# A change to a kernel

A Trainium2 kernel in raw Bass. Each change is traced through the code before it is run; then its result is given, and at the end why.

## The inputs

From the reference program:

~~~python
kernel_name = 'mk_flamingo_gated_d4_seqx_r8_c46f9c'
~~~

The reference program's inputs, by name, type and shape:

~~~text
x: float32 [8, 256, 128]
ctx_1024: float32 [8, 256, 128]
mask_BxS2_ik0: int32 [8, 256]
g_xattn: float32 [4]
g_ffn: float32 [4]
L0_xattn_Wq: float32 [128, 128]
L0_xattn_bq: float32 [128]
L0_xattn_Wk: float32 [128, 128]
L0_xattn_bk: float32 [128]
L0_xattn_Wv: float32 [128, 128]
L0_xattn_bv: float32 [128]
L0_xattn_Wo: float32 [128, 128]
L0_xattn_bo: float32 [128]
L0_ffn_base_w: float32 [128, 128]
L0_ffn_base_b: float32 [128]
L0_ffn_lora_A: float32 [8, 128, 16]
L0_ffn_lora_B: float32 [8, 16, 128]
L0_ffn_router_w: float32 [8, 128]
L0_ffn_router_b: float32 [8]
L1_xattn_Wq: float32 [128, 128]
L1_xattn_Wk: float32 [128, 128]
L1_xattn_Wv: float32 [128, 128]
L1_xattn_bv: float32 [128]
L1_xattn_Wo: float32 [128, 128]
L1_xattn_bo: float32 [128]
L1_ffn_router_w: float32 [64, 128]
L1_ffn_e_bias: float32 [64]
L1_ffn_Wg: float32 [64, 128, 64]
L1_ffn_Wu: float32 [64, 128, 64]
L1_ffn_Wd: float32 [64, 64, 128]
L1_ffn_SWg: float32 [128, 128]
L1_ffn_SWu: float32 [128, 128]
L1_ffn_SWd: float32 [128, 128]
L2_xattn_w_q: float32 [128, 128]
L2_xattn_w_k: float32 [128, 128]
L2_xattn_w_v: float32 [128, 128]
L2_xattn_w_o: float32 [128, 128]
L2_ffn_router_w: float32 [128, 14]
L2_ffn_w1: float32 [14, 128, 256]
L2_ffn_b1: float32 [14, 256]
L2_ffn_w2: float32 [14, 256, 128]
L2_ffn_b2: float32 [14, 128]
L3_xattn_Wq: float32 [128, 128]
L3_xattn_Wk: float32 [128, 128]
L3_xattn_Wv: float32 [128, 128]
L3_xattn_Wo: float32 [128, 128]
L3_xattn_bq: float32 [128]
L3_xattn_bk: float32 [128]
L3_xattn_bv: float32 [128]
L3_xattn_bo: float32 [128]
L3_ffn_q_w: float32 [128, 128]
L3_ffn_q_b: float32 [128]
L3_ffn_k_w: float32 [128, 64]
L3_ffn_k_b: float32 [64]
L3_ffn_v_w: float32 [128, 64]
L3_ffn_v_b: float32 [64]
L3_ffn_o_w: float32 [128, 128]
L3_ffn_o_b: float32 [128]
L3_ffn_router_w: float32 [128, 8]
L3_ffn_router_b: float32 [8]
L3_ffn_w1: float32 [8, 128, 256]
L3_ffn_b1: float32 [8, 256]
L3_ffn_w2: float32 [8, 256, 128]
L3_ffn_b2: float32 [8, 128]
~~~

## The kernel

This version passes the check below. Parts that the changes do not touch are left out, as marked.

~~~python
from contextlib import ExitStack
import concourse.bass as bass
from concourse import mybir
F32 = mybir.dt.float32
F16 = mybir.dt.float16
BF16 = mybir.dt.bfloat16
I32 = mybir.dt.int32
ACT = mybir.ActivationFunctionType
ALU = mybir.AluOpType
AX = mybir.AxisListType
P = 128
B, S, D = 8, 256, 128
T = B * S
NT = T // P
CH = 512
NC = T // CH
H, DH = 16, 8
EPS = 1e-5
BIG = float(2.0 ** 100)
# ... lines 20 to 32 left out
MOE = [
    dict(E=8, J=1, f=ACT.Identity),
    dict(E=64, J=32, f=ACT.Silu),
    dict(E=14, J=28, f=ACT.Gelu),
    dict(E=8, J=16, f=ACT.Gelu),
# ... lines 38 to 42 left out
W_OFF, n = {}, 0
for _l in range(5):
    for _k in "qkvo":
        W_OFF[_k, _l] = n
        n += D
for _k in ("base", "loraA", "loraB"):
    W_OFF[_k] = n
# ... lines 50 to 53 left out
W_N = n
# ... lines 55 to 72 left out
for _k, _w in (("base", D), (("r", 0), 8), (("r", 3), 8), ("ebias", 64), ("g", 8)):
    R_OFF[_k] = n
    n += _w
R_N = n
# ... lines 77 to 85 stand in the diff
        def sb(name, shape, dt=F32):
            return ctx.enter_context(nc.sbuf_tensor(name, shape, dt))
        def sem(name):
# ... lines 89 to 95 stand in the diff
        xh = ao[:].bitcast(F16).rearrange("p (a t) -> p a t", a=2)
        wp = sb("wp", [P, W_N])
        wf = sb("wf", [P, WF])
        cols = sb("cols", [P, C_N])
        rows = sb("rows", [P, R_N])
        b2 = sb("b2", [28, 2, D])
        b2h = sb("b2h", [28, 2, 2, D], F16)
        ident = sb("ident", [P, P])
        identh = sb("identh", [P, P], F16)
        maskq = sb("maskq", [P, 2, 3, P], BF16)
        place = sb("place", [P, 2, P], BF16)
        sel = sb("sel", [P, 2 * T], F16)
        before = sb("before", [P, P], F16)
# ... lines 109 to 115 stand in the diff
        V = sb("V", [P, NT, H, VW])
        stats = sb("stats", [P, NT, 6])
        mom = sb("mom", [P, 6, NT])
        rstd = sb("rstd", [P, NT])
        neghalf = sb("neghalf", [P, NT])
        top = sb("top", [P, NT, 8])
        small = sb("small", [P, 4, NT, 8])
        coefT = sb("coefT", [P, T], F16)
        biasrow = coefT[0:H, :]
        Qs = sb("Qs", [P, 4, 4, S], F16)
        Ks = sb("Ks", [P, 4, 4, S], F16)
# ... lines 127 to 131 left out
        work = sb("work", [P, 5248])
        kf = work[:, 0:2048].rearrange("p (k c) -> p k c", k=4)
        parts = work[:, 2048:4096].bitcast(F16).rearrange("p (k a c) -> p k a c", k=4, a=2)
        prob = work[:, 0:4096].rearrange("p (r c) -> p r c", r=8)
        outT = work[:, 4096:5120].rearrange("p (k c) -> p k c", k=2)
        maskf = work[:, 0:1536].rearrange("p (two c m k) -> p two c m k", two=2, c=2, m=3)
        placef = work[:, 1536:2048].rearrange("p (two c k) -> p two c k", two=2, c=2)
        rt = work[:, 0:4096].rearrange("p (r t e) -> p r t e", r=4, t=NT)
        coef = work[:, 4224:5248].bitcast(F16).rearrange("p (t e) -> p t e", t=NT)
        hid = work[:, 0:2048].rearrange("p (r k c) -> p r k c", r=2, k=2)
        hparts = work[:, 2048:4096].bitcast(F16).rearrange("p (r k c) -> p r k c", r=4, k=2)
        yT = work[:, 4096:4608]
# ... lines 144 to 150 stand in the diff
        crows_late = Ks[:].rearrange("p b a t -> p (b a t)").bitcast(F32)[0:64, :].rearrange("p (c k) -> p c k", c=NC)
        weighted_ring = Ks[:].rearrange("p b a t -> p (b a t)").bitcast(F32).rearrange("p (k c) -> p k c", k=4)
# ... lines 153 to 162 stand in the diff
        for l in range(4):
            attention_stage(nc, st, sem, l, dr)
            if l == 3:
                attention_stage(nc, st, sem, 4, dr)
            if l == 2:
                sorted_stage(nc, st, sem, dr)
                continue
            route_stage(nc, st, sem, l, dr)
# ... lines 171 to 180 left out
class StageSemaphores:
    COUNT = 44
# ... lines 183 to 190 left out
    def next_stage(self):
        for s in self.open:
            self.nc.release_semaphore(s)
        last = range(self.first[self.turn], self.first[self.turn] + self.COUNT)
# ... lines 195 to 202 left out
def bc(ap, shape):
    return ap.to_broadcast(shape)
def setup_stage(nc, st, dr, sem):
    ps, x, wp, cols, rows, b2 = (st[k] for k in ("ps", "x", "wp", "cols", "rows", "b2"))
    ao, ctxT, ident, work, xnT = st["ao"], st["ctxT"], st["ident"], st["work"], st["xnT"]
# ... lines 208 to 221 left out
    with nc.Block() as block:
        @block.sync
        def _(sp):
            sp.dma_start(ao[:].rearrange("p (t d) -> p t d", d=D),
                         dr["ctx"].rearrange("b (t p) d -> p (b t) d", p=P)).then_inc(s_ctx, 16)
            sp.dma_start(ident[:], dr["ident"]).then_inc(s_ctx, 16)
            sp.dma_start(maskrow, dr["mask"].rearrange("b (o s) -> o (b s)", o=1)).then_inc(s_keys, 16)
            sp.dma_start(mask16, dr["mask"].rearrange("b (t p) -> (b t) p", p=P)).then_inc(s_keys, 16)
            sp.dma_start(x[:].rearrange("p (t d) -> p t d", d=D),
                         dr["x"].rearrange("b (t p) d -> p (b t) d", p=P)).then_inc(s_x, 16)
            sp.dma_start(work[:, 4224:4352], dr["causal"][:, 1, :]).then_inc(s_strict, 16)
            sp.dma_start(wp[:], dr["wpack"]).then_inc(s_in, 16)
            sp.dma_start(cols[:], dr["cols"]).then_inc(s_in, 16)
            sp.dma_start(rows[:], dr["rows"].partition_broadcast(P)).then_inc(s_in, 16)
            sp.dma_start(b2[:], dr["b2"].rearrange("a e d -> e a d")).then_inc(s_in, 16)
# ... lines 237 to 242 left out
        def _(pe):
# ... lines 244 to 250 left out
            for c in range(NC):
                pe.matmul(ps[:, 4 + c, :], ones, keeprow[:, c * CH:(c + 1) * CH], start=True, stop=True).then_inc(s_spread, 1)
            pe.wait_ge(s_copied, 1)
            pe.transpose(ps[:, 0, 0:NT], keep16, ident[0:16, 0:16]).then_inc(s_q, 1)
            pe.wait_ge(s_copied, 2)
            pe.wait_ge(s_strict, 16)
            pe.transpose(ps[:, 1, 0:P], work[:, 4224:4352], ident[:]).then_inc(s_u, 1)
        @block.gpsimd
        def _(pool):
            pool.memset(krows, -HALF).then_inc(s_krows, 1)
            pool.memset(st["mx"][:], 0.0)
            pool.memset(st["V"][:], 1.0)
            pool.memset(st["zeros"][:], 0.0)
# ... lines 264 to 273 stand in the diff
            pool.wait_ge(s_var, 1)
            pool.tensor_tensor(st["rstd"][:], st["mom"][:, 5, :], st["neghalf"][:], ALU.pow)
        @block.scalar
        def _(act):
            for i in range(4):
                r = slice(32 * i, 32 * i + 32)
                for odd in range(2):
                    act.dma_start(st["maskf"][r, odd], dr["causal"].rearrange(
                        "(c r two) m k -> two r c m k", c=2, two=2)[odd]).then_inc(s_mask, 16)
                    act.dma_start(st["placef"][r, odd], dr["ident"].rearrange(
                        "(c r two) k -> two r c k", c=2, two=2)[odd]).then_inc(s_mask, 16)
            for c in range(NC):
                act.wait_ge(s_t, c + 1)
                act.copy(ctxT[:, c * CH:(c + 1) * CH], ps[:, c, :]).then_inc(s_copied, 1)
# ... lines 288 to 293 left out
        def _(dve):
# ... lines 295 to 297 left out
            dve.memset(st["sel"][0:4, 0:T], HALF).then_inc(s_qrows, 1)
# ... lines 299 to 303 left out
            dve.tensor_copy(st["identh"][:], ident[:])
# ... lines 305 to 308 left out
            dve.tensor_scalar(st["placef"][:, 1], st["placef"][:, 1], float(2.0 ** -40), None,
                              ALU.mult).then_inc(s_scaled, 1)
# ... lines 311 to 321 left out
            dve.tensor_scalar(st["before"][:], ps[:, 1, 0:P], 0.0, None, ALU.is_equal)
            dve.wait_ge(s_in, 64)
            dve.tensor_copy(st["b2h"][:, 0], b2[:])
            dve.drain()
            dve.tensor_tensor(st["b2h"][:, 1], b2[:], st["b2h"][:, 0], ALU.subtract)
# ... lines 327 to 330 left out
def variance(nc, st, dve, at, s_var):
    stats, mom = st["stats"], st["mom"]
# ... lines 333 to 341 left out
    dve.scalar_tensor_tensor(mom[:, 5, at], mom[:, 3, at], 0.25, mom[:, 2, at], ALU.mult, ALU.add).then_inc(s_var, 1)
# ... lines 343 to 349 left out
def inverse_deviation(st, pool, s_var):
    for n, at in enumerate((FIRST_TILES, LAST_TILES)):
        pool.wait_ge(s_var, n + 1)
# ... lines 353 to 367 stand in the diff
    act.copy(st["xnT"][:, c * CH:(c + 1) * CH], st["ps"][:, bank, :]).then_inc(s_xc, 1)
def load_batch(st, queue, b, loaded):
    for dst, src in ((st["Qs"], st["scrQ"]), (st["Ks"], st["scrK"])):
        queue.dma_start(dst[:, b % 4], src[:, :, :, b * S:(b + 1) * S].rearrange("i r a t -> (i r) a t")).then_inc(
            loaded, 16)
def load_experts(nc, st, sp, l, dr):
    for i, k in enumerate(("wg", "wu", "wd") if l == 1 else ("w1", "w2")):
        n = MOE[l]["cols"]
        sp.dma_start(st["wf"][:, i * n:(i + 1) * n], dr[f"L{l}_{k}"]).then_inc(st["wsem"][l], 16)
# ... lines 377 to 380 left out
def ring_places():
    rows_at, turn_at, out_at, place = {}, {}, {}, 0
# ... lines 383 to 395 left out
ROWS_AT, TURN_AT, OUT_AT = ring_places()
STEPS = out_step(3) + 2
PARTS = [("k", 0), ("k", 1), ("q", 0), ("k", 2), ("q", 1), ("k", 3), ("q", 2), ("q", 3)]
def attention_stage(nc, st, sem, a, dr):
# ... lines 400 to 403 left out
    ps, wp, cols, rows, V, kf, parts, biasrow = (
        st[k] for k in ("ps", "wp", "cols", "rows", "V", "kf", "parts", "biasrow"))
    Qs, Ks, prob, ao, outT, rsum, xnT = (st[k] for k in ("Qs", "Ks", "prob", "ao", "outT", "rsum", "xnT"))
    maskq, place, bmax, mx, mxT, ident = (st[k] for k in ("maskq", "place", "bmax", "mx", "mxT", "ident"))
    x, wf, whi, keep = (st[k] for k in ("x", "wf", "whi", "keep"))
# ... lines 409 to 415 left out
    s_xn, s_xt, s_xc, s_var = (sem(f"p{a}_{k}") for k in ("xn", "xt", "xc", "var"))
    projected, high, low, low_masked, kept = (
        sem(f"p{a}_{k}") for k in ("projected", "high", "low", "low_masked", "kept"))
    written = [sem(f"p{a}_written{k}") for k in range(4)]
# ... lines 420 to 449 left out
    with nc.Block() as block:
        @block.tensor
        def _(pe):
            def project(p):
                kind, c = PARTS[p]
# ... lines 455 to 480 left out
            def row_piece(n, i, j):
                slot, at, r = where(n, i)
                bank = 2 * (ROWS_AT[n] % 2) + i
                M, q, k = ps[:, bank, :], Qs[r, slot, at, :], Ks[r, slot, at, :]
# ... lines 485 to 488 left out
                else:
                    c = j - 2
                    kind = maskq[r, c, 0:2, 64 * c:128] if causal == "strict" else \
# ... lines 492 to 496 left out
            def score_piece(m, i, j):
                slot, at, r = where(m, i)
                bank = 4 + (2 * m + i) % 3
                M, q, k = ps[:, bank, :], Qs[r, slot, at, :], Ks[r, slot, at, :]
# ... lines 501 to 504 left out
                else:
                    c = j - 2
                    to = blocks(bank)[:, 0:3:2, 64 * c:64 * c + 64]
                    at = place[r, c:c + 1, 64 * c:64 * c + 64]
# ... lines 509 to 521 left out
            def values(k):
                b, at = k // 4, k % 4
# ... lines 524 to 535 left out
            def turn_sums(u):
# ... lines 537 to 539 left out
                for c in range(4):
                    at = 256 * (c % 2) + 128 * (c // 2)
# ... lines 542 to 746 left out
        def _(pool):
# ... lines 748 to 753 left out
            wparts = wf[:].bitcast(F16).rearrange("p (c two) -> p two c", two=2)
            for u in range(NUNIT):
# ... lines 756 to 770 left out
                at = slice(origin + cut * (u - first_unit),
                           min(origin + cut * (u - first_unit + 1), MOE[layer]["mats"] * MOE[layer]["cols"]))
                part = whi[:, 0:at.stop - at.start]
# ... lines 774 to 782 left out
        def _(sp):
            def write(p):
                kind, c = PARTS[p]
                scr, groups = {"k": (st["scrK"], (0, 2, 1)), "q": (st["scrQ"], (0, 1, 2))}[kind]
                tokens = slice(c * CH, (c + 1) * CH)
                for n, g in enumerate(groups):
# ... lines 789 to 792 left out
                    sp.dma_start(scr[:, 8 * g:8 * g + 8, :, tokens].rearrange("i d a t -> (d a) i t"),
                                 parts[:, p % 4, n // 2, :]).then_inc(written[p % 4], 16)
            def load(b):
                for kind in "kq":
                    p = PARTS.index((kind, b // 2))
                    sp.wait_ge(written[p % 4], 48 * (p // 4 + 1))
# ... lines 799 to 815 left out
            def maxima(u):
                sp.wait_ge(max_turned, u + 1)
                b, half = u // 2, u % 2
                rows_of = Qs[25:128:32, b % 4, 2 * half:2 * half + 2, :].rearrange("i a (c b r) -> i b (a c) r", c=2, b=4)
                for k in range(4):
                    sp.dma_start(rows_of[:, k], mxT[32 * k:32 * k + 4, u % 2]).then_inc(max_in[u % 2], 16)
            for n in range(NPAIR + 2):
# ... lines 823 to 829 stand in the diff
                if n >= 19 and n % 8 == 3 and (n - 19) // 8 + 4 < B:
                    b = (n - 19) // 8 + 4
                    for i in range(2):
                        sp.wait_ge(scored[i], 8 * (b - 3))
# ... lines 834 to 837 left out
def route_stage(nc, st, sem, l, dr):
    ended = sem.next_stage()
    ps, xnT, wp, rows, rt, top, small, coef = (
        st[k] for k in ("ps", "xnT", "wp", "rows", "rt", "top", "small", "coef"))
    E = MOE[l]["E"]
    own = l == 3
    s_xn, s_xt, s_xc = (sem(f"r{l}_{k}") for k in ("xn", "xt", "xc"))
    s_l, s_d, s_a, s_c, s_t = (sem(f"r{l}_{k}") for k in ("logits", "shifted", "exps", "coefs", "turned"))
    lg = ps[:, 0:2, :].rearrange("p b c -> p (b c)")[:, 0:NT * E].rearrange("p (t e) -> p t e", e=E)
    A, Bf, Cf, Df = (rt[:, i, :, 0:E] for i in range(4))
# ... lines 848 to 851 left out
    crows = st["crows"] if l == 1 else st["crows_late"]
    def wide(v, e=E):
        return bc(v.rearrange("p (t o) -> p t o", o=1), [P, NT, e])
    with nc.Block() as block:
        @block.sync
        def _(sp):
            if l >= 1:
                for c in range(NC):
                    sp.wait_ge(s_copied, c + 1)
                    sp.dma_start(st["scrC"][0:E, c * CH:(c + 1) * CH], crows[0:E, c, :]).then_inc(st["s_coef"], 16)
        @block.tensor
        def _(pe):
# ... lines 864 to 866 left out
            for t in range(NT):
                if not own and t % 4 == 0:
                    pe.wait_ge(s_xc, t // 4 + 1)
# ... lines 870 to 918 left out
        def _(dve):
# ... lines 920 to 970 left out
            else:
# ... lines 972 to 980 left out
                dve.tensor_tensor(Bf, A, wide(top[:, :, 0]), ALU.subtract).then_inc(s_d, 1)
# ... lines 982 to 995 left out
            if l != 2:
# ... lines 997 to 1006 left out
                dve.tensor_tensor(Bf, Bf, wide(s1), ALU.mult)
# ... lines 1008 to 1013 left out
            dve.tensor_tensor(coef[:, :, E:2 * E], Bf, coef[:, :, 0:E], ALU.subtract).then_inc(s_c, 1)
def sorted_stage(nc, st, sem, dr):
    ended = sem.next_stage()
# ... lines 1017 to 1030 stand in the diff
        return work[:, at:at + n]
# ... lines 1032 to 1097 stand in the diff
                    pe.wait_ge(second, j // 4 + 1)
                if j >= 3:
                    pe.wait_ge(acted, 2 * (j - 2))
                for b in range(2):
                    for i, (wpart, xpart) in enumerate(PRODUCTS):
                        ins = pe.matmul(ps[:, HB + j % 3, b * P:(b + 1) * P],
                                        wparts[:, wpart, bass.ds(expert[j] + b * P, P)],
# ... lines 1105 to 1123 stand in the diff
            for j in range(TILES + LAGT):
                if j % 4 == 1 and j // 4 + 1 < GROUPS:
                    turn_sorted(j // 4 + 1)
                if j < TILES:
                    do_up(j)
                if j >= LAGT:
                    do_down(j - LAGT)
        @block.scalar
# ... lines 1132 to 1151 stand in the diff
                    first_parts(j // 4 + 1)
                act.wait_ge(up, j + 1)
                if j >= 3:
                    act.wait_ge(split, j - 2)
# ... lines 1156 to 1198 stand in the diff
            dve.tensor_tensor(t1, t1, M, ALU.mult)
            dve.drain()
# ... lines 1201 to 1212 stand in the diff
            dve.wait_ge(exps, 1)
            dve.tensor_reduce(total, Bx, AX.X, ALU.add)
            dve.drain()
# ... lines 1216 to 1227 stand in the diff
                    second_parts(j // 4 + 1)
                dve.wait_ge(acted, 2 * j + 2)
                if j >= 3:
                    dve.wait_ge(down, j - 2)
                dve.tensor_copy(hparts[:, j % 3, 0, :], h32[:, j % 3, :])
                dve.drain()
# ... lines 1234 to 1278 stand in the diff
    E = MOE[0]["E"]
    up, acted, weighed, down = (sem(f"e0_{k}") for k in ("up", "copied", "weighed", "down"))
    s_var = sem("e0_var")
    GB, CB, YB = 0, 2, 4
    g = st["gate"][:, 4:5]
    base, down_w, up_w = (wp[:, W_OFF[k]:W_OFF[k] + D] for k in ("base", "loraB", "loraA"))
    with nc.Block() as block:
# ... lines 1286 to 1290 left out
        def _(pe):
# ... lines 1292 to 1301 left out
            for c in range(NC):
# ... lines 1303 to 1311 left out
                ins.then_inc(down, 1)
        @block.scalar
        def _(act):
            for c in range(NC):
# ... lines 1316 to 1318 left out
                act.copy(hid[:, c % 2, 0, :], ps[:, GB + c % 2, :]).then_inc(acted, 1)
        @block.vector
        def _(dve):
            x3 = x[:].rearrange("p (t d) -> p t d", d=D)
            bias = st["rows"][:, R_OFF["base"]:R_OFF["base"] + D].rearrange("p (o d) -> p o d", o=1)
            dve.scalar_tensor_tensor(x3, bc(bias, [P, NT, D]), g, x3, ALU.mult, ALU.add)
            def weigh(c):
                dve.wait_ge(acted, c + 1)
                if c >= 2:
                    dve.wait_ge(down, c - 1)
                dve.tensor_tensor(hid[:, c % 2, 1, :], hid[:, c % 2, 0, :], ps[:, CB + c % 2, :],
                                  ALU.mult).then_inc(weighed, 1)
            def add(c):
# ... lines 1332 to 1342 left out
def expert_stage(nc, st, sem, l):
    ended = sem.next_stage()
    ps, x, xn, xh, wf, cols, hid, hparts, yT, sel, coefT, b2h = (
        st[k] for k in ("ps", "x", "xn", "xh", "wf", "cols", "hid", "hparts", "yT", "sel", "coefT", "b2h"))
    m_ = MOE[l]
    E, f, N, per = m_["E"], m_["f"], m_["blocks"], 1 if l == 1 else 2
# ... lines 1349 to 1351 left out
    up, acted, weighed, first, second, down = (
        sem(f"e{l}_{k}") for k in ("up", "activated", "weighed", "first_part", "second_part", "down"))
    copied, turned, added, s_var = (sem(f"e{l}_{k}") for k in ("y_copied", "y_turned", "y_added", "var"))
    GB, UB, CB, YB = 0, 2, 4, 6
# ... lines 1356 to 1360 left out
    wparts = wf[:].bitcast(F16).rearrange("p (c two) -> p two c", two=2)
# ... lines 1362 to 1376 left out
    with nc.Block() as block:
# ... lines 1378 to 1459 left out
        def _(act):
# ... lines 1461 to 1467 left out
            def first_part(c, s, r):
                m = N * c
                act.wait_ge(down, s + m)
                act.wait_ge(weighed, s + (m + 2))
                act.copy(hparts[:, (m + r - 1) % 4, 0, :], weighted(m + r - 1)).then_inc(first, 1)
            def copy_output(c):
                if c > 0:
                    act.wait_ge(turned, c)
                act.wait_ge(down, N * (c + 1) + 4)
                act.copy(yT, ps[:, YB + c % 2, :]).then_inc(copied, 1)
            for c in range(NC):
                def step(s, r):
# ... lines 1480 to 1482 left out
                    if c > 0 and r == LAG:
                        copy_output(c - 1)
                steps(c, act, step)
            first_part(NC, 0, 0)
            copy_output(NC - 1)
        @block.vector
# ... lines 1489 to 1495 stand in the diff
                q = E * c + r // 2
                coef = cwide[:, (r - 1) % 4 if gated else q % 4, :]
                dve.wait_ge(acted, s + (m + 1))
# ... lines 1499 to 1502 left out
                if gated and isinstance(s, int) and s == 0:
                    dve.tensor_tensor(h1, h0, ps[:, UB + (m + r) % 2, :], ALU.mult).then_inc(weighed, 1)
# ... lines 1505 to 1510 left out
                dve.tensor_tensor(h1, h0, coef, ALU.mult).then_inc(weighed, 1)
            def add(c):
                dve.wait_ge(turned, c + 1)
                xc = x[:, c * CH:(c + 1) * CH]
                dve.scalar_tensor_tensor(xc, ps[:, YB + c % 2, :], g, xc, ALU.mult, ALU.add).then_inc(added, 1)
# ... lines 1516 to 1523 left out
def kernel(**inputs):
# ... lines 1525 to 1530 left out
    def pad_heads(w):
        return np.concatenate([w.reshape(w.shape[0], H, 4), np.zeros((w.shape[0], H, 4), np.float32)],
                              axis=2).reshape(w.shape[0], H * DH)
# ... lines 1534 to 1565 left out
    sel = np.zeros((P, SEL_N), np.float16)
    for l in range(4):
        E = MOE[l]["E"]
# ... lines 1569 to 1580 left out
    def down(w2):
        return w2.transpose(1, 0, 2).reshape(P, -1)
    b2 = np.zeros((2, 28, D), np.float32)
# ... lines 1584 to 1598 left out
    dr = {k: nc.dram_tensor(f"in_{k}", v.shape, mybir.dt.from_np(v.dtype), kind="ExternalInput").ap()
# ... lines 1600 to 1604 left out
~~~

## The check

Each version is built for the chip and then run in the instruction-level simulator with its race detector on. The run must end, and the outputs must be finite and agree with the reference within bounds. A version can fail by a data race, a semaphore race, a deadlock, NaN or inf, wrong values, a read of memory that it has not written, or a refusal by the build. The simulator fills memory that was never written with NaN and refuses most reads of bytes that still belong to an earlier tile.

## Change 1, to the kernel above

~~~diff
--- before.py
+++ after.py
@@ -77,9 +77,11 @@
 SEL_OFF = {0: 0, 1: 128, 2: 128 + 32 * 128, 3: 128 + 32 * 128 + 14 * 128}
 SEL_N = 128 * (1 + 32 + 14 + 8)
 WF = 3 * 33 * 128
+XW = D + 1
 TILES = NT + 13
 SLOTS = TILES * P
 GROUPS = (TILES + 3) // 4
+PAIRS = (TILES + 1) // 2
 SPLIT = {0: (1, 7, 528, 0), 1: (1, 0, 495, 9 * 528), 2: (2, 5, 652, 0), 3: (3, 8, 256, 0), 4: (3, 0, 128, 8 * 256)}
 def build(nc, dr, out):
     with ExitStack() as ctx:
@@ -89,7 +91,7 @@
             return ctx.enter_context(nc.semaphore(name))
         ps = ctx.enter_context(nc.psum_tensor("ps", [P, 8, CH], F32))
         x = sb("x", [P, NT * D])
-        xn = sb("xn", [P, NT * D])
+        xn = sb("xn", [P, NT * XW])
         xnT = sb("xnT", [P, T])
         ctxT = sb("ctxT", [P, T])
         ao = sb("ao", [P, T])
@@ -109,7 +111,7 @@
         ones16 = sb("ones16", [P, P], F16)
         count = sb("count", [P, 32])
         tri = sb("tri", [P, 14, 14])
-        zeros = sb("zeros", [P, P])
+        zeros = sb("zeros", [P, XW])
         keep = sb("keep", [P, T], BF16)
         qkeep = sb("qkeep", [P, NT])
         gate = sb("gate", [P, 8])
@@ -144,7 +146,7 @@
         scrQ = nc.dram_tensor("scrQ", [4, 32, 4, T], F16, kind="Internal").ap()
         scrK = nc.dram_tensor("scrK", [4, 32, 4, T], F16, kind="Internal").ap()
         scrC = nc.dram_tensor("scrC", [64, T], F32, kind="Internal").ap()
-        crows = xn[0:64, :].rearrange("p (c k) -> p c k", c=NC)
+        crows = xn[0:64, 0:T].rearrange("p (c k) -> p c k", c=NC)
         cwide = Qs[:].rearrange("p b a t -> p (b a t)").bitcast(F32).rearrange("p (k c) -> p k c", k=4)
         wsem = [sem(f"experts_loaded{l}") for l in range(4)]
         s_coef = sem("coefs_written")
@@ -153,10 +155,10 @@
         s_out = sem("s_out")
         s_const = sem("fixed_rows_written")
         s_zero = sem("slots_zeroed")
-        s_scattered = sem("rows_scattered")
-        s_gathered = [sem(f"rows_gathered{c}") for c in range(NC)]
-        scrX = nc.dram_tensor("scrX", [SLOTS, D], F32, kind="Internal").ap()
-        scrY = nc.dram_tensor("scrY", [SLOTS, D], F32, kind="Internal").ap()
+        s_scattered = [sem(f"rows_scattered{k}") for k in range(2)]
+        s_returned = [sem(f"rows_returned{k}") for k in range(4)]
+        scrX = nc.dram_tensor("scrX", [SLOTS, XW], F32, kind="Internal").ap()
+        scrO = nc.dram_tensor("scrO", [T + 1, D], F32, kind="Internal").ap()
         st = dict(locals())
         sem = StageSemaphores(nc)
         setup_stage(nc, st, dr, sem)
@@ -264,10 +266,10 @@
             pool.memset(st["ones16"][:], 1.0)
             pool.memset(st["tri"][:], 0.0)
             for j in range(TILES):
-                pool.memset(st["count"][:, j:j + 1], float(j))
+                pool.memset(st["count"][:, j:j + 1], float(P * j))
             pool.drain()
-            for e in range(14):
-                pool.memset(st["tri"][:, e, 0:e + 1], 1.0)
+            for e in range(1, 14):
+                pool.memset(st["tri"][:, e, 0:e], float(P))
             pool.wait_ge(s_mask, 256)
             pool.wait_ge(s_scaled, 1)
             pool.tensor_tensor(st["place"][:], st["placef"][:, 0], st["placef"][:, 1], ALU.add)
@@ -353,15 +355,14 @@
         pool.tensor_tensor(st["rstd"][:, at], st["mom"][:, 5, at], st["neghalf"][:, at], ALU.pow)
 def apply_norm(st, dve, c, s_xn):
     for t in range(4 * c, 4 * c + 4):
-        tile = slice(t * D, (t + 1) * D)
-        ins = dve.tensor_scalar(st["xn"][:, tile], st["x"][:, tile], st["mom"][:, 4, t:t + 1],
+        ins = dve.tensor_scalar(st["xn"][:, t * XW:t * XW + D], st["x"][:, t * D:(t + 1) * D], st["mom"][:, 4, t:t + 1],
                                 st["rstd"][:, t:t + 1], ALU.subtract, ALU.mult)
     ins.then_inc(s_xn, 1)
 def turn_normed(st, pe, c, bank, s_xn, s_xt):
     pe.wait_ge(s_xn, c + 1)
     for k in range(4):
         t = 4 * c + k
-        ins = pe.transpose(st["ps"][:, bank, k * P:(k + 1) * P], st["xn"][:, t * D:(t + 1) * D], st["ident"][:])
+        ins = pe.transpose(st["ps"][:, bank, k * P:(k + 1) * P], st["xn"][:, t * XW:t * XW + D], st["ident"][:])
     ins.then_inc(s_xt, 1)
 def copy_normed(st, act, c, bank, s_xt, s_xc):
     act.wait_ge(s_xt, c + 1)
@@ -823,7 +824,7 @@
                 if a == 0 and n == 56:
                     sp.dma_start(st["sel"][:, 0:P], dr["sel"][:, 0:P]).then_inc(st["wsem"][0], 16)
                     sp.dma_start(st["scrX"].rearrange("(j p) d -> p j d", p=P),
-                                 st["zeros"][:].rearrange("p (o d) -> p o d", o=1).to_broadcast([P, TILES, D])).then_inc(
+                                 st["zeros"][:].rearrange("p (o d) -> p o d", o=1).to_broadcast([P, TILES, XW])).then_inc(
                                      st["s_zero"], 16)
                 if n >= 6 and n % 4 == 2:
                     maxima((n - 6) // 4)
@@ -1017,14 +1018,16 @@
     l, E, N = 2, 14, 28
     ps, x, xn, xnT, wp, cols, work, top, small = (
         st[k] for k in ("ps", "x", "xn", "xnT", "wp", "cols", "work", "top", "small"))
-    sel, Qs, Ks, scrX, scrY = (st[k] for k in ("sel", "Qs", "Ks", "scrX", "scrY"))
+    sel, Qs, Ks, scrX, scrO, coefT, b2h = (st[k] for k in ("sel", "Qs", "Ks", "scrX", "scrO", "coefT", "b2h"))
     s_xn, s_xt, s_xc, s_var = (sem(f"m_{k}") for k in ("xn", "xt", "xc", "var"))
     logits, picked, ranked, placed, numbered = (
         sem(f"m_{k}") for k in ("logits", "picked", "ranked", "placed", "numbered"))
-    shifted, exps, b2_in, b2_split = (sem(f"m_{k}") for k in ("shifted", "exps", "b2_loaded", "b2_split"))
-    scattered, gathered = st["s_scattered"], st["s_gathered"]
-    written = [sem(f"m_written{k}") for k in range(2)]
+    shifted, exps = (sem(f"m_{k}") for k in ("shifted", "exps"))
+    chosen_turned, chosen_copied, b2_made, b2_added = (
+        sem(f"m_{k}") for k in ("chosen_turned", "chosen_copied", "b2_made", "b2_added"))
+    scattered, returned = st["s_scattered"], st["s_returned"]
     sorted_in = [sem(f"m_sorted_in{g}") for g in range(GROUPS)]
+    back_in = [sem(f"m_back_in{c}") for c in range(NC)]
     turned, first, second = (sem(f"m_{k}") for k in ("sorted_turned", "sorted_first", "sorted_second"))
     up, acted, split, down, copied = (sem(f"m_{k}") for k in ("up", "activated", "hidden_split", "down", "y_copied"))
     def part(at, n):
@@ -1032,66 +1035,86 @@
     A, Bx, Dm, t1 = (part(at, NT * E).rearrange("p (t e) -> p t e", e=E) for at in (0, 256, 512, 768))
     cmp = part(1024, E * 16).rearrange("p (e k) -> p e k", k=16)
     trit = part(1280, E * E).rearrange("p (e k) -> p e k", k=E)
-    cmp2 = work[0:1, 1536:1536 + TILES * E].rearrange("p (j e) -> p j e", e=E)
+    cmp2 = work[0:1, 1536:1536 + TILES * (E - 1)].rearrange("p (j e) -> p j e", e=E - 1)
     h32 = part(2048, 768).rearrange("p (r c) -> p r c", r=3)
     hparts = part(2816, 768).bitcast(F16).rearrange("p (r k c) -> p r k c", r=3, k=2)
     M = part(3584, 112).bitcast(F16).rearrange("p (t e) -> p t e", e=E)
-    share, tiles, ends, start = (part(at, E) for at in (3712, 3728, 3744, 3760))
+    tiles, start = (part(at, E) for at in (3712, 3728))
     posf, total, coefg = (part(at, NT) for at in (3776, 3824, 3808))
     pos = part(3792, NT).bitcast(mybir.dt.uint32)
     owner = work[0:1, 3904:3904 + TILES]
     at256 = work[0:1, 3840:3840 + TILES].bitcast(I32)
     at2 = work[0:1, 3872:3872 + TILES].bitcast(I32)
-    ys = part(4096, 1024).rearrange("p (k c) -> p k c", k=2)
+    ys = part(4096, 1024).rearrange("p (k c) -> p k c", k=4)
     only = small[:, 3, :, :]
     xhi, xlo = (q[:].rearrange("p b a t -> p (b a t)") for q in (Qs, Ks))
-    b2row = Ks[:].rearrange("p b a t -> p (b a t)").bitcast(F32)[0:1, 0:E * D]
-    b2w = sel[0:1, 0:2 * E * D].rearrange("p (e k d) -> p e k d", e=E, k=2)
-    b2flat = sel[0:1, 0:2 * E * D]
-    lg = ps[:, 0, 0:NT * E].rearrange("p (t e) -> p t e", e=E)
+    LB = (0, 2, 3, 4)
+    lg = [ps[:, LB[c], 0:4 * E].rearrange("p (t e) -> p t e", e=E) for c in range(NC)]
     rank = ps[:, 1, 0:(NT + 1) * E].rearrange("p (t e) -> p t e", e=E)
+    chosen = ps[:, 2:4, :].rearrange("p b c -> p (b c)").bitcast(F16)
     wparts = st["wf"][:].bitcast(F16).rearrange("p (c two) -> p two c", two=2)
     PRODUCTS = ((0, 0), (0, 1), (1, 0))
-    LAGT = 2
+    LAGT, SOON = 2, 10
     HB, YB = 2, 5
     g = st["gate"][:, 4 + l:5 + l]
     def in_group(gr):
         return min(4, TILES - 4 * gr)
-    def sorted32(gr):
-        at = (xnT if gr < 4 else st["ao"])[:, gr % 4 * CH:gr % 4 * CH + in_group(gr) * D]
-        return at
+    def sorted_tile(j):
+        buf = (xnT[:], st["ao"][:], sel[:].bitcast(F32))[j // 12]
+        return buf[:, j % 12 * XW:(j % 12 + 1) * XW]
+    def sorted_group(gr):
+        buf = (xnT[:], st["ao"][:], sel[:].bitcast(F32))[gr // 3]
+        return buf[:, gr % 3 * 4 * XW:(gr % 3 * 4 + in_group(gr)) * XW].rearrange("p (k d) -> p k d", d=XW)
+    def in_pair(pr):
+        return min(2, TILES - 2 * pr)
     def wide(v, e):
         return bc(v.rearrange("p (t o) -> p t o", o=1), [P, v.shape[1], e])
     with nc.Block() as block:
         @block.tensor
         def _(pe):
-            for c in range(NC):
-                turn_normed(st, pe, c, 4 + c, s_xn, s_xt)
+            def count_chosen(c):
+                pe.wait_ge(picked, c + 1)
+                pe.matmul(rank[:, 4 * c:4 * c + 4, :], st["before"][:], M[:, 4 * c:4 * c + 4, :], start=False, stop=False)
+                for t in range(4 * c, 4 * c + 4):
+                    ins = pe.matmul(rank[:, t + 1:NT + 1, :], st["ones16"][:], bc(M[:, t:t + 1, :], [P, NT - t, E]),
+                                    start=False, stop=(t == NT - 1))
+                ins.then_inc(ranked, 1)
+            pe.matmul(ps[:, 1, 0:(NT + 1) * E], st["ones16"][:],
+                      st["zeros"][:].bitcast(F16)[:, 0:(NT + 1) * E], start=True, stop=False)
+            turn_normed(st, pe, 0, 4, s_xn, s_xt)
+            for c in range(NC):
+                if c + 1 < NC:
+                    turn_normed(st, pe, c + 1, 5 + c, s_xn, s_xt)
+                pe.wait_ge(s_xc, c + 1)
+                for t in range(4 * c, 4 * c + 4):
+                    ins = pe.matmul(lg[c][:, t - 4 * c, :], xnT[:, t * P:(t + 1) * P], wp[:, W_OFF["r", l]:W_OFF["r", l] + E],
+                                    start=True, stop=True)
+                ins.then_inc(logits, 1)
+                if c > 0:
+                    count_chosen(c - 1)
+            count_chosen(NC - 1)
             for t in range(NT):
-                if t % 4 == 0:
-                    pe.wait_ge(s_xc, t // 4 + 1)
-                ins = pe.matmul(lg[:, t, :], xnT[:, t * P:(t + 1) * P], wp[:, W_OFF["r", l]:W_OFF["r", l] + E],
-                                start=True, stop=True)
-            ins.then_inc(logits, 1)
-            pe.wait_ge(picked, 1)
-            pe.matmul(rank[:, 0:NT, :], st["before"][:], M, start=True, stop=False)
-            pe.matmul(rank[:, NT, :], st["ones16"][:], M[:, 0, :], start=False, stop=False)
-            for t in range(NT):
-                last = NT if t == 0 else NT + 1
-                ins = pe.matmul(rank[:, t + 1:last, :], st["ones16"][:],
-                                bc(M[:, t:t + 1, :], [P, last - t - 1, E]), start=False, stop=(t == NT - 1))
-            ins.then_inc(ranked, 1)
+                ins = pe.transpose(chosen[0:E, t * P:(t + 1) * P], M[:, t, :], st["identh"][:])
+            ins.then_inc(chosen_turned, 1)
             pe.wait_ge(numbered, 1)
             expert = [pe.value_load(at256[:, j:j + 1], min_val=0, max_val=13 * 256) for j in range(TILES)]
+            pe.wait_ge(chosen_copied, 1)
+            for c in range(NC):
+                for t in range(4 * c, 4 * c + 4):
+                    for k in range(2):
+                        ins = pe.matmul(ps[:, 4 + c, t % 4 * P:(t % 4 + 1) * P], coefT[0:E, t * P:(t + 1) * P],
+                                        b2h[0:E, k, 0, :], start=(k == 0), stop=(k == 1))
+                ins.then_inc(b2_made, 1)
+            pe.wait_ge(b2_added, NC)
+            pe.wait_ge(scattered[0], 16 * SOON)
+            for k in range(40):
+                pe.matmul(ps[:, 7, :], st["place"][0:32, 0, :], st["keep"][0:32, 0:CH], start=True, stop=True)
             def turn_sorted(gr):
                 pe.wait_ge(sorted_in[gr], 16)
-                if gr == 0:
-                    pe.wait_ge(placed, 1)
                 if gr >= 2:
                     pe.wait_ge(second, gr - 1)
-                at = sorted32(gr)
                 for k in range(in_group(gr)):
-                    ins = pe.transpose(ps[:, gr % 2, k * P:(k + 1) * P], at[:, k * P:(k + 1) * P], st["ident"][:])
+                    ins = pe.transpose(ps[:, gr % 2, k * P:(k + 1) * P], sorted_tile(4 * gr + k)[:, 0:D], st["ident"][:])
                 ins.then_inc(turned, 1)
             def do_up(j):
                 if j % 4 == 0:
@@ -1105,19 +1128,14 @@
                                         (xhi, xlo)[xpart][:, j * P:(j + 1) * P], start=(i == 0), stop=(i == 2))
                 ins.then_inc(up, 1)
             def do_down(j):
-                if j == 0:
-                    pe.wait_ge(b2_split, 1)
                 pe.wait_ge(split, j + 1)
                 if j % 4 == 0 and j >= 8:
-                    pe.wait_ge(copied, j // 4 - 1)
+                    pe.wait_ge(copied, 2 * (j // 4 - 1))
                 y = ps[:, YB + j // 4 % 2, j % 4 * P:(j % 4 + 1) * P]
-                for k in range(2):
-                    pe.matmul(y, st["ones16"][0:1, :], b2flat[:, bass.ds(expert[j] + k * D, D)], start=(k == 0),
-                              stop=False)
                 for b in range(2):
                     for i, (wpart, hpart) in enumerate(PRODUCTS):
                         ins = pe.matmul(y, hparts[:, j % 3, hpart, b * P:(b + 1) * P],
-                                        wparts[:, wpart, bass.ds(expert[j] + (N * P + b * P), P)], start=False,
+                                        wparts[:, wpart, bass.ds(expert[j] + (N * P + b * P), P)], start=(b == 0 and i == 0),
                                         stop=(b == 1 and i == 2))
                 ins.then_inc(down, 1)
             turn_sorted(0)
@@ -1132,20 +1150,22 @@
         def _(act):
             for c in range(NC):
                 copy_normed(st, act, c, 4 + c, s_xt, s_xc)
-            act.wait_ge(shifted, 1)
+            act.wait_ge(shifted, NC)
             act.activation(Bx, Bx, ACT.Exp).then_inc(exps, 1)
+            act.wait_ge(chosen_turned, 1)
+            act.copy(coefT[0:E, :], chosen[0:E, :]).then_inc(chosen_copied, 1)
             act.wait_ge(numbered, 1)
             bias_at = [act.value_load(at2[:, j:j + 1], min_val=0, max_val=26) for j in range(TILES)]
             def first_parts(gr):
                 act.wait_ge(turned, gr + 1)
                 n = in_group(gr) * P
                 act.copy(xhi[:, gr * CH:gr * CH + n], ps[:, gr % 2, 0:n]).then_inc(first, 1)
-            def copy_output(gr):
-                act.wait_ge(down, min(4 * gr + 4, TILES))
-                if gr >= 2:
-                    act.wait_ge(written[gr % 2], 16 * (gr // 2))
-                n = in_group(gr) * P
-                act.copy(ys[:, gr % 2, 0:n], ps[:, YB + gr % 2, 0:n]).then_inc(copied, 1)
+            def copy_output(pr):
+                act.wait_ge(down, min(2 * pr + 2, TILES))
+                if pr >= 4:
+                    act.wait_ge(returned[pr % 4], 32 * (pr // 4))
+                n = in_pair(pr) * P
+                act.copy(ys[:, pr % 4, 0:n], ps[:, YB + pr // 2 % 2, pr % 2 * 256:pr % 2 * 256 + n]).then_inc(copied, 1)
             first_parts(0)
             for j in range(TILES):
                 if j % 4 == 1 and j // 4 + 1 < GROUPS:
@@ -1156,43 +1176,43 @@
                 for b in range(2):
                     act.activation(h32[:, j % 3, b * P:(b + 1) * P], ps[:, HB + j % 3, b * P:(b + 1) * P], ACT.Gelu,
                                    bias=cols[:, bass.ds(bias_at[j] + (C_OFF["b1", 2] + b), 1)]).then_inc(acted, 1)
-                if j % 4 == 3 and j >= 7:
-                    copy_output(j // 4 - 1)
-            copy_output(GROUPS - 2)
-            copy_output(GROUPS - 1)
+                if j % 2 == 0 and j >= 4:
+                    copy_output((j - 4) // 2)
+            for pr in range((TILES - 5) // 2 + 1, PAIRS):
+                copy_output(pr)
         @block.vector
         def _(dve):
-            for c in range(NC):
-                apply_norm(st, dve, c, s_xn)
+            def choose(c):
+                at = slice(4 * c, 4 * c + 4)
+                dve.wait_ge(logits, c + 1)
+                dve.tensor_copy(A[:, at], lg[c])
+                dve.drain()
+                for t in range(4 * c, 4 * c + 4):
+                    dve.max(top[:, t, :], A[:, t, :])
+                dve.drain()
+                dve.tensor_copy(only[:, at, 0], top[:, at, 0])
+                dve.tensor_tensor(Bx[:, at], A[:, at], wide(top[:, at, 0], E), ALU.subtract).then_inc(shifted, 1)
+                dve.drain()
+                for t in range(4 * c, 4 * c + 4):
+                    dve.match_replace(Dm[:, t, :], only[:, t, :], A[:, t, :], -BIG)
+                dve.drain()
+                dve.tensor_scalar(M[:, at], Dm[:, at], -BIG / 2, None, ALU.is_le).then_inc(picked, 1)
+            apply_norm(st, dve, 0, s_xn)
             dve.memset(only, BIG)
-            dve.wait_ge(logits, 1)
-            dve.tensor_copy(A, lg)
-            dve.drain()
-            for t in range(NT):
-                dve.max(top[:, t, :], A[:, t, :])
-            dve.drain()
-            dve.tensor_copy(only[:, :, 0], top[:, :, 0])
-            dve.tensor_tensor(Bx, A, wide(top[:, :, 0], E), ALU.subtract).then_inc(shifted, 1)
-            dve.drain()
-            for t in range(NT):
-                dve.match_replace(Dm[:, t, :], only[:, t, :], A[:, t, :], -BIG)
-            dve.drain()
-            dve.tensor_scalar(M, Dm, -BIG / 2, None, ALU.is_le).then_inc(picked, 1)
-            dve.wait_ge(ranked, 1)
-            dve.tensor_scalar(share, rank[:, NT, :], 1.0 / P, None, ALU.mult)
-            dve.drain()
-            dve.tensor_tensor(cmp, bc(share.rearrange("p (e o) -> p e o", o=1), [P, E, 16]),
+            apply_norm(st, dve, 1, s_xn)
+            for c in range(NC):
+                if c + 2 < NC:
+                    apply_norm(st, dve, c + 2, s_xn)
+                choose(c)
+            dve.wait_ge(ranked, NC)
+            dve.tensor_tensor(cmp, bc(rank[:, NT, :].rearrange("p (e o) -> p e o", o=1), [P, E, 16]),
                               bc(st["count"][:, 0:16].rearrange("p (o k) -> p o k", o=1), [P, E, 16]), ALU.is_gt)
             dve.drain()
             dve.tensor_reduce(tiles, cmp, AX.X, ALU.add)
             dve.drain()
             dve.tensor_tensor(trit, st["tri"][:], bc(tiles.rearrange("p (o k) -> p o k", o=1), [P, E, E]), ALU.mult)
             dve.drain()
-            dve.tensor_reduce(ends, trit, AX.X, ALU.add)
-            dve.drain()
-            dve.tensor_tensor(start, ends, tiles, ALU.subtract)
-            dve.drain()
-            dve.tensor_scalar(start, start, float(P), None, ALU.mult)
+            dve.tensor_reduce(start, trit, AX.X, ALU.add)
             dve.drain()
             dve.tensor_tensor(t1, rank[:, 0:NT, :], bc(start.rearrange("p (o e) -> p o e", o=1), [P, NT, E]), ALU.add)
             dve.drain()
@@ -1201,12 +1221,10 @@
             dve.tensor_reduce(posf, t1, AX.X, ALU.add)
             dve.drain()
             dve.tensor_copy(pos, posf).then_inc(placed, 1)
-            dve.tensor_tensor(cmp2, bc(ends[0:1].rearrange("p (o e) -> p o e", o=1), [1, TILES, E]),
-                              bc(st["count"][0:1, 0:TILES].rearrange("p (j o) -> p j o", o=1), [1, TILES, E]), ALU.is_le)
+            dve.tensor_tensor(cmp2, bc(start[0:1, 1:E].rearrange("p (o e) -> p o e", o=1), [1, TILES, E - 1]),
+                              bc(st["count"][0:1, 0:TILES].rearrange("p (j o) -> p j o", o=1), [1, TILES, E - 1]), ALU.is_le)
             dve.drain()
             dve.tensor_reduce(owner, cmp2, AX.X, ALU.add)
-            dve.drain()
-            dve.tensor_scalar(owner, owner, 13.0, None, ALU.min)
             dve.drain()
             dve.tensor_scalar(at256, owner, 256.0, None, ALU.mult)
             dve.tensor_scalar(at2, owner, 2.0, None, ALU.mult).then_inc(numbered, 1)
@@ -1216,12 +1234,19 @@
             dve.reciprocal(coefg, total)
             dve.drain()
             dve.tensor_scalar(coefg, coefg, g, None, ALU.mult)
+            dve.drain()
+            for c in range(NC):
+                dve.wait_ge(b2_made, c + 1)
+                for t in range(4 * c, 4 * c + 4):
+                    xt = x[:, t * D:(t + 1) * D]
+                    ins = dve.scalar_tensor_tensor(xt, ps[:, 4 + c, t % 4 * P:(t % 4 + 1) * P], coefg[:, t:t + 1], xt,
+                                                   ALU.mult, ALU.add)
+                ins.then_inc(b2_added, 1)
             def second_parts(gr):
                 dve.wait_ge(first, gr + 1)
                 n = in_group(gr) * P
                 dve.tensor_tensor(xlo[:, gr * CH:gr * CH + n], ps[:, gr % 2, 0:n], xhi[:, gr * CH:gr * CH + n],
                                   ALU.subtract).then_inc(second, 1)
-            dve.wait_ge(b2_split, 1)
             second_parts(0)
             for j in range(TILES):
                 if j % 4 == 1 and j // 4 + 1 < GROUPS:
@@ -1234,45 +1259,43 @@
                 dve.tensor_tensor(hparts[:, j % 3, 1, :], h32[:, j % 3, :], hparts[:, j % 3, 0, :],
                                   ALU.subtract).then_inc(split, 1)
             for c in range(NC):
-                dve.wait_ge(gathered[c], 64)
+                dve.wait_ge(back_in[c], 16)
                 for t in range(4 * c, 4 * c + 4):
-                    tile = slice(t * D, (t + 1) * D)
-                    dve.scalar_tensor_tensor(x[:, tile], xn[:, tile], coefg[:, t:t + 1], x[:, tile], ALU.mult, ALU.add)
+                    xt = x[:, t * D:(t + 1) * D]
+                    dve.scalar_tensor_tensor(xt, xn[:, t * XW:t * XW + D], coefg[:, t:t + 1], xt, ALU.mult, ALU.add)
                 added_chunk(nc, st, dve, c, s_var)
         @block.gpsimd
         def _(pool):
             pool.sem_clear(ended)
-            pool.wait_ge(b2_in, 16)
-            row = b2row.rearrange("p (e d) -> p e d", e=E)
-            pool.tensor_copy(b2w[:, :, 0, :], row)
+            pool.iota(xn[:].bitcast(I32).rearrange("p (t w) -> p t w", w=XW)[:, :, D], [[P, NT]], base=1,
+                      channel_multiplier=1)
             pool.drain()
-            pool.tensor_tensor(b2w[:, :, 1, :], row, b2w[:, :, 0, :], ALU.subtract).then_inc(b2_split, 1)
             pool.wait_ge(st["s_zero"], 16)
             pool.wait_ge(placed, 1)
             for t in range(NT):
                 pool.indirect_dma_start(scrX, bass.IndirectOffsetOnAxis(ap=pos[:, t:t + 1], axis=0),
-                                        xn[:, t * D:(t + 1) * D], None).then_inc(scattered, 16)
-            for k in range(2):
-                pool.wait_ge(written[k], 16 * ((GROUPS + 1 - k) // 2))
-            for t in range(NT):
-                pool.indirect_dma_start(xn[:, t * D:(t + 1) * D], None, scrY,
-                                        bass.IndirectOffsetOnAxis(ap=pos[:, t:t + 1], axis=0)).then_inc(gathered[t // 4], 16)
+                                        xn[:, t * XW:(t + 1) * XW], None).then_inc(scattered[t >= SOON], 16)
+            for j in range(TILES):
+                pr = j // 2
+                if j % 2 == 0:
+                    pool.wait_ge(copied, pr + 1)
+                slot = sorted_tile(j)[:, D:XW].bitcast(mybir.dt.uint32)
+                pool.indirect_dma_start(scrO, bass.IndirectOffsetOnAxis(ap=slot, axis=0),
+                                        ys[:, pr % 4, j % 2 * P:(j % 2 + 1) * P], None).then_inc(returned[pr % 4], 16)
             inverse_deviation(st, pool, s_var)
         @block.sync
         def _(sp):
-            sp.dma_start(b2row.rearrange("p (e d) -> p e d", e=E),
-                         dr["b2"][0:1, 0:E, :]).then_inc(b2_in, 16)
-            sp.wait_ge(scattered, 16 * NT)
+            sp.wait_ge(scattered[0], 16 * SOON)
+            sp.wait_ge(scattered[1], 16 * (NT - SOON))
             for gr in range(GROUPS):
                 n = in_group(gr)
-                sp.dma_start(sorted32(gr).rearrange("p (k d) -> p k d", d=D),
-                             scrX[4 * gr * P:(4 * gr + n) * P, :].rearrange("(k p) d -> p k d", p=P)).then_inc(
-                                 sorted_in[gr], 16)
-            for gr in range(GROUPS):
-                n = in_group(gr)
-                sp.wait_ge(copied, gr + 1)
-                sp.dma_start(scrY[4 * gr * P:(4 * gr + n) * P, :].rearrange("(k p) d -> p k d", p=P),
-                             ys[:, gr % 2, 0:n * P].rearrange("p (k d) -> p k d", d=D)).then_inc(written[gr % 2], 16)
+                sp.dma_start(sorted_group(gr), scrX[4 * gr * P:(4 * gr + n) * P, :].rearrange("(k p) d -> p k d", p=P)).then_inc(
+                    sorted_in[gr], 16)
+            for k in range(4):
+                sp.wait_ge(returned[k], 16 * sum(in_pair(pr) for pr in range(k, PAIRS, 4)))
+            for c in range(NC):
+                sp.dma_start(xn[:].rearrange("p (t w) -> p t w", w=XW)[:, 4 * c:4 * c + 4, 0:D],
+                             scrO[1 + c * CH:1 + (c + 1) * CH, :].rearrange("(t p) d -> p t d", p=P)).then_inc(back_in[c], 16)
 def adapter_stage(nc, st, sem):
     ended = sem.next_stage()
     ps, x, xnT, wp, hid, sel, coefT = (st[k] for k in ("ps", "x", "xnT", "wp", "hid", "sel", "coefT"))
@@ -1489,7 +1512,8 @@
         def _(dve):
             dve.sem_inc(weighed, 2)
             if l == 3:
-                dve.scalar_tensor_tensor(x[:], xn[:], g, x[:], ALU.mult, ALU.add)
+                x3, xn3 = (v.rearrange("p (t d) -> p t d", t=NT)[:, :, 0:D] for v in (x[:], xn[:]))
+                dve.scalar_tensor_tensor(x3, xn3, g, x3, ALU.mult, ALU.add)
             def weigh(c, s, r):
                 m = N * c
                 h0, h1 = act_out(m + r), weighted(m + r)
~~~

### Trace

1. The hunks in order.
 - Constants: `XW = 129`, `PAIRS = 15` (`TILES = 29`, `GROUPS = 8`).
 - Buffers: `xn` is [P, 2064], `zeros` is [P, 129], and `crows` is cut to `xn[0:64, 0:T]`.
 - Persistent names: two `s_scattered` and four `s_returned`; `scrX` is [3712, 129], `scrO` is [2049, 128], and `scrY` is gone.
 - Setup: `count` holds 128*j, and `tri` is strict with value 128.
 - `apply_norm` and `turn_normed` use stride XW. The zeroing DMA is widened.
 - Sorted stage names: new semaphores, `ys` with four parts, `lg` in banks 0, 2, 3, 4, and `chosen` in banks 2-3.
 - PE: routing by chunk, transposes of M, a b2 product in banks 4-7, and 40 matmuls into bank 7. The bias matmuls are removed from `do_down`.
 - ACT: a `coefT` copy, and output copies by pairs.
 - DVE: `choose(c)`, new prefix arithmetic, and b2 added into `x`.
 - Pool: iota, scatter, and scatter back to `scrO`. SP: loads and final reload.
 - Layer 3: strided `xn` in the final addition.

2. Routing chunks. Can PE and DVE block each other? PE turns chunks 0 and 1, computes logits 0, turns 2, computes logits 1, then `count_chosen(0)` waits `picked` 1. DVE normalises 0, 1, 2, runs `choose(0)`, normalises 3, then runs `choose(1)`. Chunk 3 is normalised before `logits` 2 is awaited, so there is no cycle. `lg[3]` is bank 4, which held turned chunk 0; `pe.wait_ge(s_xc, c + 1)` with c=3 follows ACT's read of it.

3. Rank accumulation. The opening matmul writes 17*14 = 238 columns from `zeros` seen as F16, which has 258. It has `start=True`, so bits and zeros are set. Later products use `start=False`. For t=15 the broadcast has one column, `rank[:, 16:17]`. No other start touches bank 1 before DVE waits `ranked` 4. The totals accumulate correctly.

4. Prefix arithmetic. A count of 300 exceeds 0, 128 and 256, giving 3 tiles. `tri[e, 0:e] = 128` gives `start[e]` as 128 times the preceding tiles, and row 0 stays zero. `owner` counts `start[1:14] <= 128*j`, at most 13, so the removed clamp is unnecessary. `cmp2` takes 29*13 = 377 floats from 1536 to 1913. `tiles` ends at 3726, before `start` at 3728.

5. Bias product. `chosen` holds 16*128 = 2048 F16 values in two banks. The transposes follow `picked` 4, so DVE has read lg in banks 2 and 3. `coefT` is copied before PE waits `chosen_copied`. `b2h[0:E, k, 0, :]` is the high or low part of layer 2, since setup fills dim 1 with the two parts and the old stage loaded `dr["b2"][0:1]`. Banks 4-7 were read before `picked` 4. DVE reads each after its `b2_made`; `pe.wait_ge(b2_added, NC)` precedes the reuse. The value is M@b2 times `coefg`, which matches the removed bias inside y.

6. The 40 matmuls write bank 7, which nothing in the stage reads afterwards. `keep[0:32, 0:512]` is filled in left-out lines, so no finding rests on it.

7. Scatter. Iota writes 1 + p + 128*t into column 128 of each xn tile. `apply_norm` writes only columns 0-127, so they are disjoint. `pool.drain()` precedes the scatter. Zero padding rows carry index 0. PE waits 160 for ten DMAs, and SP waits 160 and 96; each is a full total.

8. Sorted storage. Tiles 0-11 use 1548 floats of `xnT`, 12-23 the same of `ao`, and 24-28 use 645 floats of `sel`, each within 2048. Group 5 holds tiles 20-23, so it does not straddle a buffer. Pool reads an index after `copied`, which follows down, up, first, turned and `sorted_in`.

9. Return path. Padding indices all name `scrO` row 0, both within a DMA and across the two DMAs of a pair. Is this harmful? The Trainium skill says a scatter's duplicate indices leave one writer's data and warns that they should be unique. The reload takes `scrO[1 + c*CH: ...]`, so row 0 never enters a result. The writes to row 0 are nevertheless unordered. That remains a possible write-write report; real rows 1-2048 are unique.

10. `ys` slots. Pair 4 waits `returned[0]` 32, the two DMAs of pair 0; pair 14 waits `returned[2]` 96, from pairs 2, 6, 10. The final waits are 128, 128, 112 and 96. The next increments need a later `copied`, so counts cannot mix. Copies made in the loop are pairs 0-12 (j=4 to 28), then 13 and 14. PE at j=8 needs `copied` 2, given by ACT at j=6. This path has no deadlock.

11. Output banks. y of tile j lies in `ps[:, YB + j // 4 % 2, ...]`, so tiles 0-3 share bank 5. The old copy waited `down` 4 for group 0, and then PE went to bank 6. The new copy waits only `act.wait_ge(down, min(2 * pr + 2, TILES))`, which is 2 for pair 0, and reads bank 5 columns 0-255. Does anything keep PE out of bank 5 then?

12. PE order is up(4), down(2), up(5), down(3). ACT reaches the copy at j=4 after `up` 5. down(2) needs `split` 3, up(5) needs `acted` 6, and down(3) needs `split` 4, which needs `acted` 8. All these are satisfied by ACT's work up to tile 3. `do_down` waits on `copied` only if `j % 4 == 0 and j >= 8`. down(3) therefore may write columns 384-511 of bank 5 while ACT reads columns 0-255. The columns are disjoint, but bank and partitions are the same.

13. The Trainium skill (PSUM) says a TensorE write and a ScalarE access in one bank and quadrant at once raise a collision, even at disjoint columns. A middle trip repeats it: pair 6 reads bank 6 after `down` 14 while tile 15 goes to the same bank. Pair 14 has only tile 28 and no later writer. Odd pairs finish a bank and are safe; even pairs 0 to 12 are exposed.

14. Remaining places. The reload into `xn` waits for all returns, and `dve.wait_ge(back_in[c], 16)` precedes each addition. The layer 3 views split 2048 by 128 and 2064 by 129 and cut both to 128 columns. The stage takes 35 semaphores, below 44. The zeroing source is 129 wide and memset in full.

15. Weighing. Arithmetic, counts and slots close. The leading fault is step 12: ACT's half-bank copy of an even pair has no order against PE's writes to the other half of the same bank. The row 0 writes of step 9 come second and are met later. Both would be reported as data races. The forecast is a PSUM bank conflict at the first output copies; a checker that compares only bytes would let that one through.

Verdict before the run: it fails with a data race (chance of passing: 42 in 100).

### Result

The version failed with a data race.

~~~text
PsumBankConflict: PSUM bank conflict (core 0): Activation READ(ps) and the earlier PE WRITE(ps) both use PSUM bank 5, partitions 0-31, and nothing orders them: the earlier instruction is PE instruction #5459 and engine Activation is only synchronized with PE instructions through #5453.
Prior Instruction I-12025 :  PE Matmult out=[dt.float32@ps_set+2816:[[4096, 128], [1, 128]]] in=[dt.float16@wf_set:R[PE_tmp_12023][[25344, 128], [2, 128]], dt.float16@work_set+6784:[[10496, 128], [1, 128]]] start_tensor_calc=False stop_tensor_calc=True tile_size=(128, 128) tile_position=(0, 0)  update:S[m_down]++1
Current Instruction I-14131 : ACT TensorCopy wait:S[m_down]>=2 out=[dt.float32@work_set+4096:[[5248, 128], [1, 256]]] in=[dt.float32@ps_set+2560:[[4096, 128], [1, 256]]]  update:S[m_y_copied]++1
~~~

## Trying a fix

Step 12 found this fault: the ACT copy I-14131, released by `m_down` 2, reads `ps_set+2560` while PE #5459 writes `ps_set+2816`, both in bank 5. Each pair needs its own bank, reused only after `copied`; free bank 7 allows banks 5 to 7 in turn.

~~~diff
--- before.py
+++ after.py
@@ -1130,7 +1130,7 @@
             def do_down(j):
                 pe.wait_ge(split, j + 1)
-                if j % 4 == 0 and j >= 8:
-                    pe.wait_ge(copied, 2 * (j // 4 - 1))
-                y = ps[:, YB + j // 4 % 2, j % 4 * P:(j % 4 + 1) * P]
+                if j % 2 == 0 and j >= 6:
+                    pe.wait_ge(copied, j // 2 - 2)
+                y = ps[:, YB + j // 2 % 3, j % 2 * P:(j % 2 + 1) * P]
                 for b in range(2):
                     for i, (wpart, hpart) in enumerate(PRODUCTS):
@@ -1166,5 +1166,5 @@
                     act.wait_ge(returned[pr % 4], 32 * (pr // 4))
                 n = in_pair(pr) * P
-                act.copy(ys[:, pr % 4, 0:n], ps[:, YB + pr // 2 % 2, pr % 2 * 256:pr % 2 * 256 + n]).then_inc(copied, 1)
+                act.copy(ys[:, pr % 4, 0:n], ps[:, YB + pr % 3, 0:n]).then_inc(copied, 1)
             first_parts(0)
             for j in range(TILES):
~~~

Pair `pr` returns to the bank of pair `pr - 3` only after `copied` reaches `pr - 2`. That copy stands in ACT step `2 * pr - 2`, before the activations that `do_up(2 * pr + 2)` already awaits, so no cycle arises. Bank 7 was last read before `b2_added` 4. The open risk is the unordered padding writes to row 0 of `scrO`, which the first fault may have hidden. Chance of passing: 66 in 100.

The patched version failed with a data race.

~~~text
RaceCondition: Single-core race (core 0)
WRITE(scrO) without proper synchronization with prior op WRITE(scrO) that updates rows_returned0 to 32, but this WRITE only waited on rows_returned0 >= 0. Both are SDMA packets (numbered per (queue, engine) ring, over the whole run, in the order their producers registered them): prior is packets on SWDGE queue 0 (qPoolDynamic) engines 6,7,8,9,10,11,12,13,14,15 (#17 on engine 0); current is packets on SWDGE queue 0 (qPoolDynamic) engines 7,8,9,10,11,12,13,14,15 (#19 on engine 0): the two DMAs spray these bytes over their engines differently (or the simulator does not know which engine moves whi [cut]
[cut]
~~~

### A second try, on top of the first

The run shows that the bank fault is gone and that the row 0 writes of step 9, hidden behind it, now show. The prior write is the scatter that raises `rows_returned0` to 32, tile 1; the current one waited only for 0. The rest is cut. Every padding row of `scrX` keeps index 0 from `zeros`, and Pool issues tiles after `copied` alone, so several DMAs write `scrO` row 0 over engines that nothing orders. The dump row of the new `scrO` set it off. Waits between DMAs would leave duplicates inside one DMA, so the repair gives each padding slot its own row. Rows 0 to 3711 serve the slots and rows from `SLOTS` serve the tokens; the maximum of the loaded index and the slot number then selects correctly.

~~~diff
--- before.py
+++ after.py
@@ -159,5 +159,5 @@
         s_returned = [sem(f"rows_returned{k}") for k in range(4)]
         scrX = nc.dram_tensor("scrX", [SLOTS, XW], F32, kind="Internal").ap()
-        scrO = nc.dram_tensor("scrO", [T + 1, D], F32, kind="Internal").ap()
+        scrO = nc.dram_tensor("scrO", [SLOTS + T, D], F32, kind="Internal").ap()
         st = dict(locals())
         sem = StageSemaphores(nc)
@@ -1044,4 +1044,6 @@
     pos = part(3792, NT).bitcast(mybir.dt.uint32)
     owner = work[0:1, 3904:3904 + TILES]
+    own_row = part(3936, TILES).bitcast(I32)
+    return_row = part(3968, TILES).bitcast(mybir.dt.uint32)
     at256 = work[0:1, 3840:3840 + TILES].bitcast(I32)
     at2 = work[0:1, 3872:3872 + TILES].bitcast(I32)
@@ -1245,4 +1247,7 @@
             def second_parts(gr):
                 dve.wait_ge(first, gr + 1)
+                for j in range(4 * gr, 4 * gr + in_group(gr)):
+                    dve.tensor_tensor(return_row[:, j:j + 1], sorted_tile(j)[:, D:XW].bitcast(I32),
+                                      own_row[:, j:j + 1], ALU.max)
                 n = in_group(gr) * P
                 dve.tensor_tensor(xlo[:, gr * CH:gr * CH + n], ps[:, gr % 2, 0:n], xhi[:, gr * CH:gr * CH + n],
@@ -1268,6 +1273,7 @@
         def _(pool):
             pool.sem_clear(ended)
-            pool.iota(xn[:].bitcast(I32).rearrange("p (t w) -> p t w", w=XW)[:, :, D], [[P, NT]], base=1,
+            pool.iota(xn[:].bitcast(I32).rearrange("p (t w) -> p t w", w=XW)[:, :, D], [[P, NT]], base=SLOTS,
                       channel_multiplier=1)
+            pool.iota(own_row, [[P, TILES]], base=0, channel_multiplier=1)
             pool.drain()
             pool.wait_ge(st["s_zero"], 16)
@@ -1280,6 +1286,5 @@
                 if j % 2 == 0:
                     pool.wait_ge(copied, pr + 1)
-                slot = sorted_tile(j)[:, D:XW].bitcast(mybir.dt.uint32)
-                pool.indirect_dma_start(scrO, bass.IndirectOffsetOnAxis(ap=slot, axis=0),
+                pool.indirect_dma_start(scrO, bass.IndirectOffsetOnAxis(ap=return_row[:, j:j + 1], axis=0),
                                         ys[:, pr % 4, j % 2 * P:(j % 2 + 1) * P], None).then_inc(returned[pr % 4], 16)
             inverse_deviation(st, pool, s_var)
@@ -1296,5 +1301,5 @@
             for c in range(NC):
                 sp.dma_start(xn[:].rearrange("p (t w) -> p t w", w=XW)[:, 4 * c:4 * c + 4, 0:D],
-                             scrO[1 + c * CH:1 + (c + 1) * CH, :].rearrange("(t p) d -> p t d", p=P)).then_inc(back_in[c], 16)
+                             scrO[SLOTS + c * CH:SLOTS + (c + 1) * CH, :].rearrange("(t p) d -> p t d", p=P)).then_inc(back_in[c], 16)
 def adapter_stage(nc, st, sem):
     ended = sem.next_stage()
~~~

All 3712 slots now name different rows. Token indices 3712 to 5759 exceed every slot number and are exact in fp32. DVE writes each index before `second`, which PE awaits before `up`; Pool reads it only after `copied`, so the chain is ordered. The two tables take `work` columns 3936 to 3964 and 3968 to 3996, which no printed stage name covers. The risks are the integer views in the build and another fault further on. Chance of passing: 77 in 100.

The patched version passed the check.

The run confirms both patches together, in the simulator and not on a chip; it does not prove each hunk alone. They cure both faults: pairs have their own banks, and return rows are unique. They cost 29 DVE instructions, one more iota, two small tables in `work` and a larger `scrO`, while the pairwise copies and the return by scatter, one DMA a tile, stay. "which no printed stage name covers" holds for `sorted_stage`, but not for every stage: `prob` and `rt` reach column 4095, for other stages.

## Why change 1 failed

Two rules decide this case. The first is in the Trainium skill's PSUM page: two engines on one bank and quadrant at once collide, even at disjoint columns. Before the change the copy waited for `min(4 * gr + 4, TILES)`, so the bank was complete. On trn2 an overlap gives an error status and mostly wrong read data, so a chip is harmed.

The second concerns DRAM. Nothing orders DMAs across engines, and even within one ring a write after an earlier write is not ordered. Two DMAs that write the same row need a wait on the first one's completion or rows of their own; inside one DMA no wait can go between two writes. Before the change each group went to its own rows of `scrY`, padding included, so none were shared. Row 0 of `scrO` is never reloaded, so this second race changes no result, although the check refuses it.

The trace in hindsight. The forecast was right for the first message. Steps 11 to 13 decided it, with the right bank, wait and rule.

Step 12 named "down(3) therefore may write columns 384-511". That write is exposed too, but the reported pair is the earlier down(2), columns 256-383, which follows up(4) on PE. Likewise in step 13 tile 14 precedes the "tile 15" named.

Step 3 is false in "For t=15 the broadcast has one column": `rank[:, 16:17, :]` is one tile entry, 14 columns.

Step 9's second fault, padding rows all sent to row 0, was real for the check: it showed once the bank fault was gone, and the patched version, in which every slot has its own row, passed. Step 9 called it only "a possible write-write report", while step 15 rightly counted it as a data race. The contents of `keep`, left open in step 6, did not stop the patched version from passing.

To carry over. When an evacuation of a PSUM bank is split into smaller pieces, check that TensorE cannot still be writing the rest of that bank; disjoint columns do not separate the two engines, so give each piece its own bank, wait for the whole bank, or hold TensorE back until the copy is done. When padding rows are scattered too, give each its own row: a shared dump row is a race between DMAs that no completion wait orders, even if nobody reads it.
